# A change to a kernel

A Trainium2 kernel in raw Bass. Each change is traced through the code before it is run; then its result is given, and at the end why.

## The inputs

From the reference program:

~~~python
kernel_name = 'mk_seq_preln_d2_jaxref_r8_5d52ce'
~~~

The reference program's inputs, by name, type and shape:

~~~text
L0_attn_x: float32 [2, 512, 512]
L0_attn_wq: float32 [512, 512]
L0_attn_bq: float32 [512]
L0_attn_wk: float32 [512, 128]
L0_attn_bk: float32 [128]
L0_attn_wv: float32 [512, 128]
L0_attn_bv: float32 [128]
L0_ffn_w1: float32 [1376, 512]
L0_ffn_w2: float32 [1376, 512]
L0_ffn_w3: float32 [512, 1376]
L1_attn_W_in: float32 [2048, 512]
L1_attn_conv_w: float32 [1024, 4]
L1_attn_conv_b: float32 [1024]
L1_attn_Wx: float32 [64, 1024]
L1_attn_dt_ln_w: float32 [32]
L1_attn_b_ln_w: float32 [16]
L1_attn_c_ln_w: float32 [16]
L1_attn_Wdt: float32 [1024, 32]
L1_attn_dt_bias: float32 [1024]
L1_attn_A: float32 [1024, 16]
L1_attn_D_param: float32 [1024]
L1_attn_W_out: float32 [512, 1024]
L1_ffn_base_w: float32 [512, 512]
L1_ffn_base_b: float32 [512]
L1_ffn_A: float32 [64, 512]
L1_ffn_B: float32 [16, 512, 64]
L1_ffn_router_w: float32 [16, 512]
~~~

## The kernel

This version passes the check below. Parts that the changes do not touch are left out, as marked.

~~~python
import itertools
import math
from contextlib import ExitStack
import numpy as np
import concourse.bass as bass
from concourse import mybir
F32 = mybir.dt.float32
BF16 = mybir.dt.bfloat16
U32 = mybir.dt.uint32
ALU = mybir.AluOpType
ACT = mybir.ActivationFunctionType
AXX = mybir.AxisListType.X
P = 128
NB, S, E = 2, 512, 512
NT = NB * S // P
TS_ = S // P
# ... lines 17 to 24 left out
KROWS = PARTS * HD
HF = 1376
NH = -(-HF // P)
BLK = 64
EDGES_N = 15
W12, W3 = range(2)
PAIRS = [tuple(range(p, min(p + 2, NH))) for p in range(0, NH, 2)]
EARLY = [(W12, 0), (W3, 0), (W3, 1)]
LATE = [(W12, h) for h in range(1, NH)] + [(W3, k) for k in range(2, len(PAIRS))]
# ... lines 34 to 43 left out
TURN = [sum(v % 2 == u % 2 for v, _ in ORDER[:t]) for t, (u, i) in enumerate(ORDER)]
# ... lines 45 to 50 left out
def plan():
    step, turn, copies, gate_up, part = 1.55, 2.8, 3.5, 7.8, 0.97
    at_, pe = {}, 0.0
    after = lambda us: math.ceil(us / step)
# ... lines 55 to 72 left out
W3_BEFORE = {h: sum(len(PAIRS[k]) for m, k in LATE[:LATE.index((W12, h))] if m == W3) + 2 * min(h, 2) for h in range(1, NH)}
DI, NS, RK, KC = 1024, 16, 32, 4
DC = DI // P
SP_ = 80
NK = DC * NB
PER = NS // 2
NQ = NK * PER
BQ_ = DC * PER
POOL_P = (3, 7)
BY_POOL = [q for q in range(NQ) if q % PER in POOL_P]
RANK = [sum(p % PER not in POOL_P for p in range(q)) for q in range(NQ + 1)]
# ... lines 84 to 107 stand in the diff
WO_FROM, WO_STEP = (70, 145, 197, 236), (11, 11, 10, 5)
WO_AT = {}
for g, t in WO_TILES:
    for i, c in enumerate(WO_GROUPS[g][1]):
        WO_AT.setdefault(WO_FROM[g] + WO_STEP[g] * t + i, []).append((g, t, c))
ADD_AT = {}
for g, t in WO_TILES:
    ADD_AT.setdefault((WO_FROM[g] + WO_STEP[g] * t + len(WO_GROUPS[g][1]) + 1) // 2, []).append(TS_ * g + t)
NADD = len(WO_TILES) + TS_
NE, RR = 16, 64
LC = RR + NE
NF4 = np.array([-1.0, -0.6961928009986877, -0.5250730514526367, -0.39491748809814453, -0.28444138169288635,
# ... lines 120 to 140 left out
SIGNS = sign_args()
CONSTS = {}
def constants():
    at, parts = 0, []
    def put(name, a):
        nonlocal at
        full = np.zeros((P, a.shape[1]), np.float32)
        full[:a.shape[0]] = a
        CONSTS[name] = (at, a.shape[1])
        parts.append(full)
        at += a.shape[1]
    p = np.arange(P)
    put("ident", np.eye(P, dtype=np.float32))
    mean = np.zeros((SP_, SP_), np.float32)
# ... lines 155 to 164 stand in the diff
        t = f(ang).astype(np.float32)
        t = np.concatenate([t, t], 1).reshape(TS_, P, HD).transpose(1, 0, 2).reshape(P, TS_ * HD)
        put(name, t)
    put("iota", np.tile(np.arange(NE, dtype=np.float32), (P, 1)))
    put("edge_bias", np.tile(np.array([c for _, c in SIGNS], np.float32), (P, 1)))
    put("eps", np.full((P, 1), 1e-6, np.float32))
    put("one", np.ones((P, 1), np.float32))
    put("mhalf", np.full((P, 4), -0.5, np.float32))
    return np.concatenate(parts, 1)
CONST = constants()
def build(nc, x, cst, wqkv, bqkv, w1, w2, w3, w_in, conv, wx, lnw, wdt, acol, w_out, base_w, base_b, lora_a, lora_b, out):
    ctx = ExitStack()
    with ctx:
        sem = lambda name: ctx.enter_context(nc.semaphore(name))
        arena = ctx.enter_context(nc.sbuf_tensor("arena", [P, 53200], F32))
        psum = ctx.enter_context(nc.psum_tensor("psum", [P, 8 * BANK], F32))
        def at(off, n, rows=P):
            return arena[0:rows, off:off + n]
        def at16(off, n, rows=P):
            return arena[0:rows, off:off + n // 2].bitcast(BF16)
        def bank(b, n=1, rows=P):
            return psum[0:rows, b * BANK:(b + n) * BANK]
        X = at(0, NT * E).rearrange("p (i e) -> p i e", e=E)
        XNT = at(4096, EC * NB * S).rearrange("p (c t) -> p c t", c=EC)
        NCST = CONST.shape[1]
        C = at(8192, NCST)
        const = lambda name, rows=P: C[0:rows, CONSTS[name][0]:CONSTS[name][0] + CONSTS[name][1]]
        assert NCST <= 1408
        small = 9600
# ... lines 194 to 231 left out
        DQ = at(o, 2 * 2 * E).rearrange("p (k w e) -> p k w e", k=2, w=2); o += 4 * E
# ... lines 233 to 235 left out
        EACC = [at(39976, 2 * BANK), at(R0 + 11008, 2 * BANK)]
# ... lines 237 to 243 left out
        ETERM = at(o, 4 * BANK).rearrange("p (k n) -> p k n", k=2); o += 4 * BANK
        AM = at(o, RING * 4 * 16).rearrange("p (k q n) -> p k q n", k=RING, q=4); o += RING * 64
        assert o <= 53200, o
        U = at(R0, DC * NB * S).rearrange("p (b c t) -> p b c t", b=NB, c=DC)
        BR = at(R0 + 8192, NS * S).rearrange("p (n t) -> p n t", n=NS)
        CR = at(R0 + 16384, NS * S).rearrange("p (n t) -> p n t", n=NS)
        o = R0 + 24576
        DB = at(o, 4 * S).rearrange("p (k n t) -> p k n t", k=2, n=2); o += 4 * S
        CV = at(o, 2 * S).rearrange("p (k t) -> p k t", k=2)
        G = [at(o, 2 * S), at(o + 2 * S, 2 * S), at(39460, 2 * S)]; o += 4 * S
        assert o <= 39460
        GN = len(G)
# ... lines 256 to 266 stand in the diff
        HF_ = at(46504, HN * 2 * S).rearrange("p (k t) -> p k t", k=HN)
        DBP = at(49576, 2 * S).rearrange("p (n t) -> p n t", n=2)
        WU = at(46504, EC * DI).rearrange("p (c n) -> p c n", c=EC)
        WX = at(50600, DC * SP_).rearrange("p (c n) -> p c n", c=DC)
        GT = at(50600, S)
# ... lines 272 to 279 stand in the diff
        BF = at(R0, NE * RR * E // P).rearrange("p (c n) -> p c n", c=NE * RR // P)
        o = R0 + 8192
        BW = at(o, EC * E).rearrange("p (c n) -> p c n", c=EC); o += EC * E
        LA = at(o, EC * LC).rearrange("p (c n) -> p c n", c=EC); o += EC * LC
# ... lines 284 to 297 left out
        ld_x = [sem("ld_x0"), sem("ld_x1")]
        ld_const, ld_qkv, ld_w3, ld_scan, ld_wo, ld_moe = (
            sem(n) for n in ("ld_const", "ld_qkv", "ld_w3", "ld_scan", "ld_wo", "ld_moe"))
        ld_w12 = [sem("ld_w12_%d" % k) for k in range(4)]
        init_done = sem("init_done")
        ln_var, ln_rstd, ln_xn, ln_tr, ln_ev = (sem(n) for n in ("ln_var", "ln_rstd", "ln_xn", "ln_tr", "ln_ev"))
        qkv_done, rope_read, rope_done, v_done = (sem(n) for n in ("qkv_done", "rope_read", "rope_done", "v_done"))
        sk_ready, sk_tr, qt_ev = (sem(n) for n in ("sk_ready", "sk_tr", "qt_ev"))
        max_ps, max_read, ms_ready, mt_tr, mt_ev, ld_rows = (
            sem(n) for n in ("max_ps", "max_read", "ms_ready", "mt_tr", "mt_ev", "ld_rows"))
        st_ps, exp_done, pv_done, os_ev, et_tr, et_used, x_attn = (
            sem(n) for n in ("st_ps", "exp_done", "pv_done", "os_ev", "et_tr", "et_used", "x_attn"))
        am_done, w3_v, e_term, e_add, w3_dq, w3_tr, w3_ev, mark_done = (
            sem(n) for n in ("am_done", "w3_v", "e_term", "e_add", "w3_dq", "w3_tr", "w3_ev", "mark_done"))
        edge_done = [sem("edge_done_a"), sem("edge_done_b")]
        nf_v, dq_done, dq_tr, dq_ev, gu_ps, silu_done, ht_done, y_ps, x_ffn = (
            sem(n) for n in ("nf_v", "dq_done", "dq_tr", "dq_ev", "gu_ps", "silu_done", "ht_done", "y_ps", "x_ffn"))
# ... lines 315 to 323 stand in the diff
        dbp_done, da_done, dbu_done, scan_done, g_done, ysum, y_done = (
            sem(n) for n in ("dbp_done", "da_done", "dbu_done", "scan_done", "g_done", "ysum", "y_done"))
        abs_done = sem("abs_done")
        wo_ps, x_scan = sem("wo_ps"), sem("x_scan")
        lg_ps, lg_ev, lg_sub, lg_exp, route_done, z_done, z_tr, z_ev, out_ps, out_done, st_out = (
            sem(n) for n in ("lg_ps", "lg_ev", "lg_sub", "lg_exp", "route_done", "z_done", "z_tr", "z_ev", "out_ps",
                             "out_done", "st_out"))
        bias_done = sem("bias_done")
        dve_step, act_step, pool_step = sem("dve_step"), sem("act_step"), sem("pool_step")
        ROWS_LD = 2 * REP * 16
        class Steps:
            def __init__(self, eng, s):
                self.eng, self.s, self.n = eng, s, 0
            def step(self, ins):
                self.n += 1
                ins.then_inc(self.s, 1)
                return self.n
            def wait(self, n=None):
                self.eng.wait_ge(self.s, self.n if n is None else n)
        block = ctx.enter_context(nc.Block())
        V, A, G_, T = nc.vector, nc.scalar, nc.gpsimd, nc.tensor
# ... lines 345 to 365 left out
        def _(sp):
            xv = x.rearrange("(i p) e -> p i e", p=P)
            sp.dma_start(X[:, 0:TS_, :], xv[:, 0:TS_, :]).then_inc(ld_x[0], 16)
            sp.dma_start(C, cst).then_inc(ld_const, 16)
            sp.dma_start(WQ, wqkv.rearrange("(c p) n -> p c n", p=P)).then_inc(ld_qkv, 16)
            sp.dma_start(BQ, bqkv.broadcast_to([P, 768])).then_inc(ld_qkv, 16)
            sp.dma_start(X[:, TS_:NT, :], xv[:, TS_:NT, :]).then_inc(ld_x[1], 16)
            def load_w12(h):
                n = ht_rows(h)
                sp.dma_start(WR[0:n, h % RING, 0, :], w1[h * P:h * P + n, :]).then_inc(ld_w12[h % RING], 16)
                sp.dma_start(WR[0:n, h % RING, 1, :], w2[h * P:h * P + n, :]).then_inc(ld_w12[h % RING], 16)
# ... lines 377 to 381 left out
            for g in range(NG):
                sp.wait_ge(mt_ev, g + 1)
                for m in range(2):
                    for j in range(REP):
                        sp.dma_start(QT[KROWS + m:KROWS + m + 1, g % 4, j, :],
                                     MTS[REP * m + j:REP * m + j + 1, g % 2, :]).then_inc(ld_rows, 16)
            for h in range(RING, NH):
                sp.wait_ge(dq_done, 2 * (h - RING + 1))
                load_w12(h)
            sp.wait_ge(dq_done, 2 * NH)
            wi = w_in.rearrange("(c p) n -> p c n", p=P)
            sp.dma_start(WU, wi[:, :, 0:DI]).then_inc(ld_wu, 16)
            sp.dma_start(CP, conv.rearrange("(c p) n -> p c n", p=P)).then_inc(ld_scan, 16)
            sp.dma_start(WX, wx.rearrange("(c p) n -> p c n", p=P)).then_inc(ld_scan, 16)
            sp.dma_start(LW, lnw).then_inc(ld_scan, 16)
            sp.dma_start(WD, wdt).then_inc(ld_scan, 16)
# ... lines 398 to 410 stand in the diff
                    sp.dma_start(WO, wo[:, 4:8, :]).then_inc(ld_wo, 16)
                if k == 13:
                    sp.wait_ge(wo_ps, 2 * TS_)
                    sp.dma_start(WO, wo[:, 0:4, :]).then_inc(ld_wo, 16)
                    sp.dma_start(BF, lora_b.rearrange("(c p) n -> p c n", p=P)).then_inc(ld_moe, 16)
            sp.wait_ge(wo_ps, 3 * TS_)
            sp.dma_start(WO, wo[:, 4:8, :]).then_inc(ld_wo, 16)
            sp.wait_ge(dbu_done, RANK[NQ])
            sp.wait_ge(dbp_done, len(BY_POOL))
            sp.dma_start(BW, base_w.rearrange("(c p) n -> p c n", p=P)).then_inc(ld_moe, 16)
            sp.dma_start(LA, lora_a.rearrange("(c p) n -> p c n", p=P)).then_inc(ld_moe, 16)
            sp.dma_start(BB, base_b.broadcast_to([P, E])).then_inc(ld_moe, 16)
            ov = out.rearrange("(i p) e -> p i e", p=P)
            for i in range(NT):
                sp.wait_ge(out_done, i + 1)
                sp.dma_start(ov[:, i, :], X[:, i, :]).then_inc(st_out, 16)
            sp.wait_ge(st_out, 16 * NT)
        @block.vector
        def _(dve):
            own = Steps(dve, dve_step)
            def statistics(k, half):
# ... lines 432 to 434 left out
                else:
                    dve.wait_ge((None, x_attn, x_ffn, x_scan)[k],
# ... lines 437 to 441 left out
                for i in tiles:
                    own.wait(n - TS_ + 1 + i % TS_)
                    m = own.step(V.bn_aggr(MV[:, i, :], ST6[:, i, :]))
                own.wait(m)
                V.tensor_scalar(VARE[:, tiles[0]:tiles[0] + TS_], MV[:, tiles[0]:tiles[0] + TS_, 1], 1e-5, None,
                                ALU.add).then_inc(ln_var, 1)
            def normalise(k, tiles=range(NT)):
                for i in tiles:
                    if i % TS_ == 0:
                        dve.wait_ge(ln_rstd, 2 * k + i // TS_ + 1)
                    if NT * k + i >= 2:
                        dve.wait_ge(ln_tr, NT * k + i - 1)
                    V.tensor_scalar(XN[:, i % 2, :], X[:, i, :], MV[:, i, 0:1], RSTD[:, i:i + 1],
                                    ALU.subtract, ALU.mult).then_inc(ln_xn, 1)
# ... lines 456 to 465 left out
            def rope(i):
# ... lines 467 to 471 left out
                own.wait()
# ... lines 473 to 583 left out
            def edge(t):
                u, i = ORDER[t]
                unit, k, done = LATE[u], TURN[t], edge_done[u % 2]
# ... lines 587 to 598 left out
                else:
                    for w in range(2):
                        part = half_of(acc, w)
                        dve.wait_ge(done, 2 * k - 1 + w)
                        V.scalar_tensor_tensor(part, half_of(mark, w), step, part, ALU.mult, ALU.add).then_inc(done, 1)
            def scale_codes(h, acc):
                n, am = ht_rows(h), AM[0:ht_rows(h), h % RING]
                for w in range(2):
                    if h >= 2:
                        dve.wait_ge(dq_tr, 2 * (h - 2) + w + 1)
                    dst = DQ[0:n, h % 2, w].rearrange("p (b k) -> p b k", k=BLK)
                    src = acc[:, w].rearrange("p (b k) -> p b k", k=BLK)
# ... lines 611 to 619 left out
            def w3_finish(k, acc):
                per, at_ = P // (BLK // 2), 0
                for p in PAIRS[k]:
                    n = ht_rows(p)
                    nb = n // (BLK // 2)
                    src = acc[:, :, at_:at_ + n].rearrange("p g (b k) -> p g b k", k=BLK // 2)
                    dst = W3G[:, :, p * P:p * P + n].rearrange("p g (b k) -> p g b k", k=BLK // 2)
# ... lines 627 to 680 left out
            def convolve(j):
                b, c = divmod(j, DC)
                dve.wait_ge(u_ps, j + 1)
                if j >= 2:
                    dve.wait_ge(u_done, j - 1)
                ps, cv = bank(j % 2), CV[:, j % 2, :]
                own.step(V.tensor_scalar(cv, ps, CP[:, c, KC - 1:KC], CP[:, c, KC:KC + 1], ALU.mult, ALU.add))
                for lag in range(1, KC):
                    own.wait()
# ... lines 690 to 692 left out
                        own.step(ins)
                    else:
                        ins.then_inc(conv_done, 1)
            def scaled_rows(b):
# ... lines 697 to 712 stand in the diff
                V.tensor_tensor(D[k % 2], D[k % 2], bank(DT), ALU.add).then_inc(d_done, 1)
            def clear(b):
                V.memset(psum[:, b * BANK:b * BANK + 1], 0.0).then_inc(zero_done, 1)
            def times_b(q):
                if q % PER in POOL_P:
# ... lines 718 to 724 stand in the diff
                    dve.wait_ge(scan_done, RANK.index(r - 1))
                V.tensor_tensor(DB[:, r % 2], bank(0).unsqueeze(1).broadcast_to([P, 2, S]), BR[:, 2 * p:2 * p + 2, :], ALU.mult)\
                 .then_inc(dbu_done, 1)
            def scan(q):
                if q % PER in POOL_P:
                    dve.wait_ge(dbp_done, BY_POOL.index(q) + 1)
                    db = DBP
                else:
                    dve.wait_ge(dbu_done, RANK[q] + 1)
                    db = DB[:, RANK[q] % 2]
                dve.wait_ge(da_done, 2 * q + 2)
                if q >= HN:
                    dve.wait_ge(g_done, q - HN + 1)
                V.tensor_tensor_scan(HF_[:, q % HN, :], bank(2 + 2 * (q % 2), 2), db.rearrange("p n t -> p (n t)"), 0.0,
                                     ALU.mult, ALU.add).then_inc(scan_done, 1)
            def gate(k):
                b, c = divmod(k, DC)
                dve.wait_ge(ysum, PER * (k + 1))
                dve.wait_ge(gs_done, k + 1)
                V.tensor_tensor(U[:, b, c, :], bank(YS), GT, ALU.mult).then_inc(y_done, 1)
            def add_scan(a, i, ps):
                dve.wait_ge(wo_ps, a + 1)
# ... lines 747 to 769 stand in the diff
                    times_b(q + 1)
                scan(q)
                for a in ADD_AT.get(q, ()):
                    g, t = divmod(a, TS_)
                    add_scan(a, TS_ * WO_GROUPS[g][0] + t, bank(MISC))
                if k >= 1 and p == 1:
                    gate(k - 1)
                if k + 1 < NK and p == 3:
# ... lines 778 to 785 stand in the diff
            for t in range(TS_):
                add_scan(len(WO_TILES) + t, TS_ + t, bank(2 + t))
            statistics(3, 1)
            normalise(3, range(TS_, NT))
            dve.wait_ge(ld_moe, 64)
            dve.wait_ge(ln_xn, 4 * NT)
            V.tensor_tensor(X, X, BB.unsqueeze(1).broadcast_to([P, NT, E]), ALU.add).then_inc(bias_done, 1)
            dve.wait_ge(bias_done, 1)
            r8 = lambda q: R8[:, q, :]
            rb = lambda a, n: a.unsqueeze(2).broadcast_to([P, NT, n])
            dve.wait_ge(lg_ev, NT)
            own.step(V.tensor_reduce(r8(0), LG[:, :, RR:LC], AXX, ALU.max))
            own.wait()
            V.tensor_tensor(PB, LG[:, :, RR:LC], rb(r8(0), NE), ALU.subtract).then_inc(lg_sub, 1)
            dve.wait_ge(lg_exp, 1)
            own.step(V.reduce_sum(r8(1), PB, AXX))
            own.wait()
            own.step(V.reciprocal(r8(2), r8(1)))
            own.wait()
            own.step(V.tensor_tensor(OH1, PB, rb(r8(2), NE), ALU.mult))
            own.wait()
            for i in range(NT):
                own.step(V.max(V8[:, i, :], OH1[:, i, :]))
            for i in range(NT):
                own.wait()
                own.step(V.max_index(I8[:, i, :], V8[:, i, :], OH1[:, i, :]))
            own.wait()
            own.step(V.tensor_copy(IF, I8[:, :, 0:2]))
            own.step(V.tensor_tensor(r8(3), V8[:, :, 0], V8[:, :, 1], ALU.add))
            own.wait()
            own.step(V.tensor_scalar(r8(0), r8(3), 1e-6, None, ALU.add))
            own.wait()
            own.step(V.reciprocal(r8(1), r8(0)))
            own.wait()
            own.step(V.tensor_scalar(r8(2), r8(1), 0.5, None, ALU.mult))
            own.wait()
            own.step(V.tensor_tensor(ROUTE_W, V8[:, :, 0:2], rb(r8(2), 2), ALU.mult))
            iota = const("iota").unsqueeze(1).broadcast_to([P, NT, NE])
            for k, oh in enumerate((OH1, OH2)):
                own.wait()
                own.step(V.tensor_tensor(oh, iota, rb(IF[:, :, k], NE), ALU.is_equal))
                own.wait()
                own.step(V.tensor_tensor(oh, oh, rb(ROUTE_W[:, :, k], NE), ALU.mult))
            own.wait()
            own.step(V.tensor_tensor(PB, OH1, OH2, ALU.add))
            own.wait()
            def low_rank(i):
                if i >= 2:
                    dve.wait_ge(z_tr, i - 1)
                V.tensor_tensor(Z[:, i % 2], PB[:, i, :].unsqueeze(2).broadcast_to([P, NE, RR]),
                                LG[:, i, 0:RR].unsqueeze(1).broadcast_to([P, NE, RR]), ALU.mult).then_inc(z_done, 1)
# ... lines 837 to 844 left out
        def _(pool):
# ... lines 846 to 853 left out
            def sums(lo, hi):
                for s in range(lo, hi):
                    u, i = divmod(s, EDGES_N)
                    if i:
# ... lines 858 to 862 left out
                        dst = codes(EARLY[u]) if i == EDGES_N - 1 else acc
                        G_.tensor_tensor(dst, acc, like(ETERM[:, s % 2], EARLY[u]), ALU.add).then_inc(e_add, 1)
            def stack(g, part):
# ... lines 866 to 869 left out
                if part == 0:
# ... lines 871 to 876 left out
                    own.wait()
                    own.step(G_.tensor_tensor(RES, r, sk[:, :, :, 0, :], ALU.subtract))
                elif part == 1:
                    own.wait()
                    own.step(G_.tensor_copy(sk[:, :, :, 4, :], RES))
                    own.wait()
# ... lines 883 to 886 left out
                else:
                    for dst, src in ((1, 4), (3, 0), (5, 0)):
                        own.step(G_.tensor_copy(k[:, :, dst, :], k[:, :, src, :]))
                    own.wait()
                    own.step(G_.tensor_copy(q[:, :, :, 5, :], LO[:, :, 0:REP]))
                    own.wait()
                    G_.tensor_copy(k[:, :, 2, :], LO[:, :, REP]).then_inc(sk_ready, 1)
            def split_max(g):
# ... lines 895 to 898 left out
                own.wait()
# ... lines 900 to 914 left out
            def times_u(k):
                b, c = divmod(k, DC)
                pool.wait_ge(d_done, k + 1)
                pool.wait_ge(u_done, NK if k else 1)
                if k >= 2:
                    pool.wait_ge(dup_done, k - 1)
                G_.tensor_tensor(DU[:, k % 2, :], D[k % 2], U[:, b, c, :], ALU.mult).then_inc(du_done, 1)
# ... lines 922 to 928 stand in the diff
                else:
                    pool.wait_ge(u_ps, NK)
                G_.tensor_tensor(DBP, DU[:, k % 2, :].unsqueeze(1).broadcast_to([P, 2, S]), BR[:, 2 * p:2 * p + 2, :], ALU.mult)\
                  .then_inc(dbp_done, 1)
# ... lines 933 to 939 stand in the diff
                G_.tensor_tensor(G[q % GN], HF_[:, q % HN, :], CR[:, 2 * p:2 * p + 2, :].rearrange("p n t -> p (n t)"), ALU.mult)\
                  .then_inc(g_done, 1)
            times_u(0)
            pool_times_b(AHEAD[-1])
            for q in range(NQ):
                k, p = q // PER, q % PER
                times_c(q)
                if p == 3 and k + 1 < NK:
# ... lines 948 to 952 left out
        def _(act):
            own = Steps(act, act_step)
            def evac_ln(k, tiles=range(NT)):
                for i in tiles:
                    act.wait_ge(ln_tr, NT * k + i + 1)
# ... lines 958 to 977 left out
            def sign(s):
# ... lines 979 to 986 left out
                src = codes(unit)
                made[s] = own.step(A.activation(like(EMARK[:, s % 2], unit), src, ACT.Sign, scale=float(SIGNS[i][0]),
                                                bias=const("edge_bias", src.shape[0])[:, i:i + 1]))
            def signs(lo, hi):
                for s in range(lo, hi):
# ... lines 992 to 996 left out
                    own.wait(made[s])
                    if i == 0:
                        dst = EACC[u % 2]
                        if u >= 2:
                            act.wait_ge(e_add, (EDGES_N - 1) * (u - 1))
                    else:
                        dst = ETERM[:, s % 2]
# ... lines 1004 to 1007 left out
            def mark(t):
# ... lines 1009 to 1014 left out
                src = codes(unit)
                A.activation(like(MARK[:, t % NMARK], unit), src, ACT.Sign, scale=float(SIGNS[i][0]),
                             bias=const("edge_bias", src.shape[0])[:, i:i + 1]).then_inc(mark_done, 1)
            for n in range(-3, NG + 1):
                for t in range(TS_):
# ... lines 1020 to 1030 left out
                    if t == 0:
                        if n >= 1:
# ... lines 1033 to 1035 left out
                            A.activation(OS[:, (n - 1) % 2, :], bank(6), ACT.Copy).then_inc(os_ev, 1)
# ... lines 1037 to 1048 left out
            def silu(h, b):
# ... lines 1050 to 1053 left out
                A.activation(SG[0:n, b * S:b * S + S], bank(2 + b)[0:n], ACT.Silu).then_inc(silu_done, 1)
            def evac_w3(p):
                m = ht_rows(p)
                act.wait_ge(w3_tr, p + 1)
                A.activation(DQ3[0:m, p, :].rearrange("p (j q r) -> p j r q", j=2, r=2),
                             bank(p % 2)[0:m].rearrange("p (j r q) -> p j r q", j=2, r=2), ACT.Copy).then_inc(w3_ev, 1)
            for t in range(2, max(AT.values()) + 1):
# ... lines 1061 to 1068 left out
                for h in range(NH):
                    if t == AT.get(("copy_early", h)):
                        for p in W3_EARLY_AFTER[h]:
                            evac_w3(p)
                    for b in range(NB):
# ... lines 1074 to 1076 left out
            def silu_u(j):
                b, c = divmod(j, DC)
                act.wait_ge(conv_done, j + 1)
                A.activation(U[:, b, c, :], CV[:, j % 2, :], ACT.Silu).then_inc(u_done, 1)
            def squares(b):
# ... lines 1082 to 1089 stand in the diff
                act.wait_ge(ms_ps, b + 1)
# ... lines 1091 to 1124 stand in the diff
                    act.wait_ge(y_done, k)
                else:
                    act.wait_ge(ssm_ps, NB)
                A.activation(GT, bank(DT), ACT.Silu).then_inc(gs_done, 1)
                A.preload_act_table_set("natural_log_exp_and_others")
            def diagonal(k):
                if k:
                    act.wait_ge(ysum, PER * (k - 1) + 1)
                A.activation(DIAG, ident, ACT.Copy, scale=CP[:, k % DC, 6:7]).then_inc(diag_done, 1)
            def softplus(k, part):
                bias = CP[:, k % DC, 5:6]
                if part == 0:
# ... lines 1137 to 1139 left out
                    A.activation(D[k % 2], bank(DT), ACT.Relu, bias=bias).then_inc(mx_done, 1)
                    act.wait_ge(mx_done, k + 1)
                    A.activation(bank(DT), bank(DT), ACT.Abs, bias=bias).then_inc(abs_done, 1)
# ... lines 1143 to 1145 left out
                else:
                    own.wait()
                    A.activation(bank(DT), bank(DT), ACT.Ln, bias=const("one")).then_inc(sp_done, 1)
            def decay(q, h):
                k, n = q // PER, 2 * (q % PER) + h
# ... lines 1151 to 1154 left out
                    act.wait_ge(scan_done, q - 1)
                A.activation(psum[:, at_ + h:at_ + S], D[k % 2][:, h:S], ACT.Exp,
                             scale=AC[:, NS * (k % DC) + n:NS * (k % DC) + n + 1]).then_inc(da_done, 1)
            for j in range(NK):
                if j == DC:
# ... lines 1160 to 1170 stand in the diff
                        softplus(0, part)
                    diagonal(0)
                    act.wait_ge(zero_done, 1)
# ... lines 1174 to 1195 stand in the diff
                    A.preload_act_table_set("natural_log_exp_and_others")
                if k and p == 0:
                    silu_gate(k - 1)
                if k + 1 < NK and p == 2:
                    softplus(k + 1, 0)
                if k + 1 < NK and p == 3:
                    softplus(k + 1, 1)
                    softplus(k + 1, 2)
                if p == 5 and k + 1 < NK:
                    diagonal(k + 1)
            silu_gate(NK - 1)
            evac_ln(3)
            for i in range(NT):
                act.wait_ge(lg_ps, i + 1)
                A.activation(LG[:, i, :], bank(4 + i % 2)[:, 0:LC], ACT.Copy).then_inc(lg_ev, 1)
            act.wait_ge(lg_sub, 1)
            A.activation(PB, PB, ACT.Exp).then_inc(lg_exp, 1)
# ... lines 1213 to 1219 left out
        def _(pe):
            def transpose_ln(k, tiles=range(NT)):
                for i in tiles:
# ... lines 1223 to 1227 left out
                    mm.then_inc(ln_tr, 1)
# ... lines 1229 to 1248 left out
            def turn_stack(g, r):
# ... lines 1250 to 1252 left out
                dst = bank(7)[0:KROWS].bitcast(BF16)
# ... lines 1254 to 1338 left out
            def out_part(rng, i):
                k, (lo, hi) = NT * rng + i, Y_RANGES[rng]
                pe.wait_ge(ht_done, 2 * hi)
                pe.wait_ge(w3_ev, hi)
# ... lines 1343 to 1381 left out
            def to_u(j, part):
                b, c = divmod(j, DC)
                if j >= 2 and part == 0:
                    pe.wait_ge(conv_done, j - 1)
                for e in range(2 * part, 2 * part + 2):
                    mm = T.matmul(bank(j % 2), WU[:, e, c * P:c * P + P], XNT[:, e, b * S:b * S + S],
                                  start=(e == 0), stop=(e == EC - 1))
                if part:
                    mm.then_inc(u_ps, 1)
            def to_ssm(j):
                b, c = divmod(j, DC)
                pe.wait_ge(u_done, j + 1)
                mm = T.matmul(bank((5, YS)[b])[0:SP_], WX[:, c, :], U[:, b, c, :], start=(c == 0), stop=(c == DC - 1))
                if c == DC - 1:
                    mm.then_inc(ssm_ps, 1)
            def mean_square(b):
# ... lines 1398 to 1419 stand in the diff
                    pe.wait_ge(pn_done, b + 1)
                if k == 1:
                    pe.wait_ge(d_done, 1)
                if k >= 2:
                    pe.wait_ge(gs_done, k - 1)
                T.matmul(bank(DT), WD[:, c * P:c * P + P], PN[b][0:RK], start=True, stop=True).then_inc(dt_ps, 1)
            def copy_du(k):
                pe.wait_ge(du_done, k + 1)
                if k:
                    pe.wait_ge(dbu_done, RANK[PER * k])
# ... lines 1430 to 1448 stand in the diff
            def sum_states(q, h):
                k, p = q // PER, q % PER
                if h == 0:
                    pe.wait_ge(g_done, q + 1)
                    if q == 0:
                        pe.wait_ge(ss_ev, NB)
                    elif p == 0:
                        pe.wait_ge(y_done, k)
                    if p == 0:
                        pe.wait_ge(diag_done, k + 1)
                        T.matmul(bank(YS), DIAG, U[:, k // DC, k % DC, :], start=True, stop=False)
                mm = T.matmul(bank(YS), ident, G[q % GN][:, h * S:h * S + S], start=False, stop=(p == PER - 1 and h == 1))
                if h:
                    mm.then_inc(ysum, 1)
            def to_gate(k, e):
# ... lines 1464 to 1470 left out
                mm = T.matmul(bank(DT), WG[:, k % 2, e, :], XNT[:, e, b * S:b * S + S], start=(e == 0), stop=(e == EC - 1))
                if e == EC - 1:
                    mm.then_inc(g_ps, 1)
            def out_scan(b, t, c, ps, first, last):
                mm = T.matmul(ps, U[:, b, c, t * P:t * P + P], WO[:, c % 4, :], start=first, stop=last)
                if last:
                    mm.then_inc(wo_ps, 1)
            def out_group(g, t, c):
                b, cs = WO_GROUPS[g]
                if c == cs[0]:
                    if t == 0:
                        pe.wait_ge(ld_wo, 16 * (g + 1))
# ... lines 1483 to 1490 stand in the diff
            for q in range(NQ + LAG):
                k, p = q // PER, q % PER
                for h in range(2):
                    u = 2 * q + h
                    if p == PER - 2 and h == 0 and k + 1 < NK:
                        copy_du(k + 1)
                    if q >= LAG:
                        sum_states(q - LAG, h)
                    if q < NQ and p == 1 and h == 0 and k + 1 < NK:
                        delta_in(k + 1)
# ... lines 1501 to 1510 stand in the diff
            pe.wait_ge(wo_ps, len(WO_TILES))
            pe.wait_ge(y_done, NK)
            pe.wait_ge(gs_done, NK)
            transpose_ln(3, range(2))
            for i, c in itertools.product(range(TS_), WO_REST):
                if i == 0 and c == WO_REST[0]:
                    pe.wait_ge(y_done, NK - 1)
                if i == 0 and c == WO_REST[-1]:
                    pe.wait_ge(y_done, NK)
                out_scan(1, i, c, bank(2 + i), c == WO_REST[0], c == WO_REST[-1])
            transpose_ln(3, range(2, NT))
            pe.wait_ge(x_scan, NADD)
# ... lines 1523 to 1589 left out
~~~

## The check

Each version is built for the chip and then run in the instruction-level simulator with its race detector on. The run must end, and the outputs must be finite and agree with the reference within bounds. A version can fail by a data race, a semaphore race, a deadlock, NaN or inf, wrong values, a read of memory that it has not written, or a refusal by the build. The simulator fills memory that was never written with NaN and refuses most reads of bytes that still belong to an earlier tile.

## Change 1, to the kernel above

~~~diff
--- before.py
+++ after.py
@@ -84,24 +84,6 @@
 AHEAD = {q - (2 if q % BQ_ == PER - 1 else 4): q for q in BY_POOL}
 LAG = 2
 GATE_U = (9, 10, 11, 13)
-FRONT = NS + 2
-ROW_J = {j: range(4 * (j - DC - 4), 4 * (j - DC - 4) + 4) for j in range(DC + 4, NK)}
-ROWS = []
-def rows():
-    r = [[("B", b, n) for n in range(NS)] for b in range(NB)]
-    c = [[("C", b, n) for n in range(NS)] for b in range(NB)]
-    ROWS.extend(r[0] + c[0])
-    for n in range(0, NS, 2):
-        ROWS.extend(r[1][n:n + 2] + c[1][n:n + 2])
-rows()
-ROW = {row: i for i, row in enumerate(ROWS)}
-ROW_AT = {}
-for i, row in enumerate(ROWS):
-    if row[1] == 0 and i >= FRONT:
-        ROW_AT.setdefault(i - FRONT, []).append(i)
-    elif row[1] == 1:
-        j, f = divmod(i - 2 * NS, 4)
-        ROW_AT.setdefault(2 * (BQ_ - PER) + 3 + int(3.1 * j + 0.8 * f), []).append(i)
 WO_GROUPS = [(0, (0, 1, 2, 3)), (0, (4, 5, 6, 7)), (1, (0, 1, 2, 3)), (1, (4, 5))]
 WO_REST = (6, 7)
 WO_TILES = [(g, t) for g in range(len(WO_GROUPS)) for t in range(TS_)]
@@ -155,10 +137,6 @@
     for a, n in ((0, RK), (RK, NS), (64, NS)):
         mean[a:a + n, a:a + n] = 1.0 / n
     put("mean", mean)
-    pick = np.zeros((SP_, NS), np.float32)
-    for part in range(3):
-        pick[32 * part:32 * part + NS] = np.eye(NS)
-    put("pick", pick)
     freq = (1.0 / 10000.0 ** (np.arange(0, HD, 2, dtype=np.float32) / np.float32(HD))).astype(np.float32)
     ang = np.arange(S, dtype=np.float32)[:, None] * freq[None, :]
     for name, f in (("cos", np.cos), ("sin", np.sin)):
@@ -256,11 +234,10 @@
         D = [at(40484, S), at(52321, S)]
         WG = at(41000, 2 * EC * P).rearrange("p (k c n) -> p k c n", k=2, c=EC)
         WO = at(42024, 4 * E).rearrange("p (c n) -> p c n", c=4)
-        SS, SQ, RMS, RES2 = (at(42024 + S * k, S, SP_) for k in range(4))
-        WB = at16(42024 + S, 2 * S, SP_).rearrange("p (k t) -> p k t", k=2)
+        SS, SQ, RMS = (at(42024 + S * k, S, SP_) for k in range(3))
+        ROWS = nc.dram_tensor("rows", (NB, 2, NS, S), F32, kind="Internal").ap()
         DU = at(44072, 2 * S).rearrange("p (k t) -> p k t", k=2)
         PN = [at(45096, S, SP_), at(45096 + S, S, SP_)]
-        BS = at16(46120, S, SP_)
         AC = at(46376, P)
         HN = 3
         HS = at(46504, HN * 2 * S).rearrange("p (k n t) -> p k n t", k=HN, n=2)
@@ -272,8 +249,6 @@
         CP = at(51240, DC * 7).rearrange("p (c n) -> p c n", n=7)
         LW = at(51296, 1, SP_)
         WD = at(51297, DI, RK)
-        CS = at16(52833, S, SP_)
-        PICK = at16(small + 144, NS * P, SP_).rearrange("p (n m) -> p n m", n=NS)
         MISC, YS, DT = 1, 6, 7
         DIAG = C[:, CONSTS["cos"][0]:CONSTS["cos"][0] + P]
         assert CONSTS["sin"] == (CONSTS["cos"][0] + P // 2, P // 2)
@@ -315,9 +290,8 @@
         u_ps, conv_done, u_done, g_ps, gs_done, ssm_ps, ss_ev, sq_done, ms_ps, rr_done, pn_done = (
             sem(n) for n in ("u_ps", "conv_done", "u_done", "g_ps", "gs_done", "ssm_ps", "ss_ev", "sq_done",
                              "ms_ps", "rr_done", "pn_done"))
-        pick_done, cs_done, bs_done, row_ps, row_ev, zero_done = (
-            sem(n) for n in ("pick_done", "cs_done", "bs_done", "row_ps", "row_ev", "zero_done"))
-        hi_done, res_done, mid_done, diag_done = (sem(n) for n in ("hi_done", "res_done", "mid_done", "diag_done"))
+        zero_done, diag_done, st_rows = (sem(n) for n in ("zero_done", "diag_done", "st_rows"))
+        ld_b, ld_c = ([sem("ld_%s%d" % (x, p)) for p in range(PER)] for x in "bc")
         dt_ps, sp_done, mx_done, d_done, du_done, dup_done = (
             sem(n) for n in ("dt_ps", "sp_done", "mx_done", "d_done", "du_done", "dup_done"))
         ld_wu, ld_ac, ld_wg = sem("ld_wu"), sem("ld_ac"), [sem("ld_wg0"), sem("ld_wg1")]
@@ -398,13 +372,43 @@
             sp.wait_ge(w3_tr, NH)
             sp.dma_start(AC, acol).then_inc(ld_ac, 16)
             wo = w_out.rearrange("(c p) n -> p c n", p=P)
+            def spread(buf, p, b, x, done):
+                rows = ROWS[b, x, 2 * p:2 * p + 2, :].rearrange("n t -> (n t)").unsqueeze(0)
+                sp.dma_start(buf[:, 2 * p:2 * p + 2, :].rearrange("p n t -> p (n t)"), rows.broadcast_to([P, 2 * S])).then_inc(done[p], 16)
+            def put_rows(b):
+                sp.wait_ge(pn_done, b + 1)
+                for x, a in enumerate((RK, 64)):
+                    sp.dma_start(ROWS[b, x], PN[b][a:a + NS]).then_inc(st_rows, 16)
+                sp.wait_ge(st_rows, 32 * (b + 1))
+            def next_rows(p):
+                q = BQ_ - PER + p
+                if q in BY_POOL:
+                    sp.wait_ge(dbp_done, BY_POOL.index(q) + 1)
+                else:
+                    sp.wait_ge(dbu_done, RANK[q] + 1)
+                spread(BR, p, 1, 0, ld_b)
+                sp.wait_ge(g_done, q + 1)
+                spread(CR, p, 1, 1, ld_c)
             for k in range(NK):
+                if k == 2:
+                    put_rows(0)
+                    for p in range(PER):
+                        spread(BR, p, 0, 0, ld_b)
+                        if p:
+                            spread(CR, p - 1, 0, 1, ld_c)
+                    spread(CR, PER - 1, 0, 1, ld_c)
+                if k == DC + 1:
+                    for p in range(PER - 2):
+                        next_rows(p)
                 if k >= 2:
                     sp.wait_ge(g_ps, k - 1)
                 c = k % DC
                 sp.dma_start(WG[:, k % 2], wi[:, :, DI + c * P:DI + c * P + P]).then_inc(ld_wg[k % 2], 16)
+                if k == DC + 1:
+                    for p in range(PER - 2, PER):
+                        next_rows(p)
                 if k == 4:
-                    sp.wait_ge(cs_done, NB)
+                    put_rows(1)
                     sp.dma_start(WO, wo[:, 0:4, :]).then_inc(ld_wo, 16)
                 if k == 10:
                     sp.wait_ge(wo_ps, TS_)
@@ -697,16 +701,6 @@
                 dve.wait_ge(rr_done, b + 1)
                 dve.wait_ge(ss_ev, b + 1)
                 V.scalar_tensor_tensor(PN[b], SS, LW[:, 0:1], RMS, ALU.mult, ALU.mult).then_inc(pn_done, 1)
-            def split(b, part):
-                x, last = divmod(part, 2)
-                dst, a = ((BS, RK), (CS, 64))[x]
-                src, hi, mid, res = (t[a:a + NS] for t in (PN[b], WB[:, 0], WB[:, 1], RES2))
-                if last:
-                    dve.wait_ge(mid_done, NB * b + x + 1)
-                    V.tensor_tensor(dst[64:64 + NS], res, mid, ALU.subtract).then_inc((bs_done, cs_done)[x], 1)
-                else:
-                    dve.wait_ge(hi_done, NB * b + x + 1)
-                    V.tensor_tensor(res, src, hi, ALU.subtract).then_inc(res_done, 1)
             def delta(k):
                 dve.wait_ge(mx_done, k + 1)
                 dve.wait_ge(sp_done, k + 1)
@@ -718,7 +712,7 @@
                     return
                 k, p, r = q // PER, q % PER, RANK[q]
                 if k % DC == 0:
-                    dve.wait_ge(row_ev, ROW["B", k // DC, 2 * p + 1] + 1)
+                    dve.wait_ge(ld_b[p], 16 * (k // DC + 1))
                 if p == 0:
                     dve.wait_ge(dup_done, k + 1)
                 if r >= 2:
@@ -747,23 +741,15 @@
                 if a >= TS_:
                     dve.wait_ge(x_scan, a - TS_ + 1)
                 V.tensor_tensor(X[:, i, :], X[:, i, :], ps, ALU.add).then_inc(x_scan, 1)
-            dve.wait_ge(ln_tr, 3 * NT)
-            own.step(V.memset(CS, 0.0))
-            own.step(V.memset(BS, 0.0))
-            own.wait()
-            V.tensor_copy(PICK, const("pick", SP_).unsqueeze(2).broadcast_to([SP_, NS, P])).then_inc(pick_done, 1)
             clear(3)
             for j in range(NK):
                 convolve(j)
                 if j == DC + 1:
                     scaled_rows(0)
-                for part in {DC + 2: (0,), DC + 3: (1, 2), DC + 4: (3,)}.get(j, ()):
-                    split(0, part)
+                    clear(5)
                 if j == NK - 2:
                     delta(0)
             times_b(0)
-            dve.wait_ge(row_ev, FRONT)
-            clear(5)
             for q in range(NQ):
                 k, p = q // PER, q % PER
                 if q + 1 < NQ:
@@ -778,8 +764,6 @@
                     delta(k + 1)
                 if q == 12:
                     scaled_rows(1)
-                if 13 <= q < 21 and q % 2:
-                    split(1, (q - 13) // 2)
             statistics(3, 0)
             gate(NK - 1)
             normalise(3, range(TS_))
@@ -922,7 +906,7 @@
             def pool_times_b(q):
                 k, p, i = q // PER, q % PER, BY_POOL.index(q)
                 if k % DC == 0:
-                    pool.wait_ge(row_ev, ROW["B", k // DC, 2 * p + 1] + 1)
+                    pool.wait_ge(ld_b[p], 16 * (k // DC + 1))
                 pool.wait_ge(du_done, k + 1)
                 if i:
                     pool.wait_ge(scan_done, BY_POOL[i - 1] + 1)
@@ -933,7 +917,7 @@
             def times_c(q):
                 k, p = q // PER, q % PER
                 if k % DC == 0:
-                    pool.wait_ge(row_ev, ROW["C", k // DC, 2 * p + 1] + 1)
+                    pool.wait_ge(ld_c[p], 16 * (k // DC + 1))
                 pool.wait_ge(scan_done, q + 1)
                 if q >= GN:
                     pool.wait_ge(ysum, q - GN + 1)
@@ -1082,8 +1066,6 @@
                 act.wait_ge(ssm_ps, b + 1)
                 if b:
                     act.wait_ge(pn_done, b)
-                    act.wait_ge(cs_done, b)
-                    act.wait_ge(bs_done, b)
                 A.activation(SQ, bank((5, YS)[b])[0:SP_], ACT.Square).then_inc(sq_done, 1)
                 A.activation(SS, bank((5, YS)[b])[0:SP_], ACT.Copy).then_inc(ss_ev, 1)
             def root(b):
@@ -1091,34 +1073,6 @@
                 own.step(A.activation(RMS, bank((DT, MISC)[b])[0:SP_], ACT.Ln, bias=const("eps", SP_)))
                 own.wait()
                 A.activation(RMS, RMS, ACT.Exp, scale=-0.5).then_inc(rr_done, 1)
-            def split(b, part):
-                x, last = divmod(part, 2)
-                dst, a = ((BS, RK), (CS, 64))[x]
-                src, hi, mid, res = (t[a:a + NS] for t in (PN[b], WB[:, 0], WB[:, 1], RES2))
-                if last:
-                    act.wait_ge(res_done, NB * b + x + 1)
-                    A.activation(dst[32:32 + NS], res, ACT.Copy)
-                    A.activation(mid, res, ACT.Copy).then_inc(mid_done, 1)
-                else:
-                    if x == 0:
-                        act.wait_ge(pn_done, b + 1)
-                        act.wait_ge(pick_done, 1)
-                    if b:
-                        act.wait_ge(row_ps, 2 * NS)
-                    A.activation(dst[0:NS], src, ACT.Copy)
-                    A.activation(hi, src, ACT.Copy).then_inc(hi_done, 1)
-            def row(i):
-                kind, b, n = ROWS[i]
-                q = BQ_ - PER + n // 2
-                act.wait_ge(row_ps, i + 1)
-                if b and kind == "C":
-                    act.wait_ge(g_done, q + 1)
-                elif b and q in BY_POOL:
-                    act.wait_ge(dbp_done, BY_POOL.index(q) + 1)
-                elif b:
-                    act.wait_ge(dbu_done, RANK[q] + 1)
-                A.activation((BR if kind == "B" else CR)[:, n, :], bank(4 + i % 2 if i < FRONT else MISC), ACT.Copy)\
-                 .then_inc(row_ev, 1)
             def silu_gate(k):
                 act.wait_ge(g_ps, k + 1)
                 if k:
@@ -1160,11 +1114,7 @@
                     squares(0)
                 if j == DC + 1:
                     root(0)
-                for i in ROW_J.get(j, ()):
-                    row(i)
                 silu_u(j)
-                for part in {DC + 1: (0,), DC + 2: (1, 2), DC + 3: (3,)}.get(j, ()):
-                    split(0, part)
                 if j == NK - 3:
                     A.preload_act_table_set("natural_log_exp_and_others")
                     for part in range(3):
@@ -1174,22 +1124,14 @@
                     act.wait_ge(ld_ac, 16)
                     for h in range(2):
                         decay(0, h)
-            for i in range(ROW_J[NK - 1][-1] + 1, FRONT):
-                row(i)
             A.preload_act_table_set("natural_log_exp_and_others")
-            act.wait_ge(row_ev, FRONT)
             act.wait_ge(zero_done, 2)
             for q in range(1, NQ):
                 k, p = q // PER, q % PER
                 for h in range(2):
                     decay(q, h)
-                for u in (2 * q - 4, 2 * q - 3):
-                    for i in ROW_AT.get(u, ()):
-                        row(i)
                 if q == 1:
                     squares(1)
-                if 12 <= q < 20 and q % 2 == 0:
-                    split(1, (q - 12) // 2)
                 if q == 11:
                     A.preload_act_table_set("natural_log")
                     root(1)
@@ -1398,22 +1340,6 @@
                 pe.wait_ge(sq_done, b + 1)
                 pe.wait_ge(ss_ev, b + 1)
                 T.matmul(bank((DT, MISC)[b])[0:SP_], const("mean", SP_), SQ, start=True, stop=True).then_inc(ms_ps, 1)
-            def row(i):
-                kind, b, n = ROWS[i]
-                if i == 0:
-                    pe.wait_ge(pick_done, 1)
-                if n == 0:
-                    pe.wait_ge(cs_done if kind == "C" else bs_done, b + 1)
-                if 2 <= i < FRONT:
-                    pe.wait_ge(row_ev, i - 1)
-                elif i == FRONT:
-                    pe.wait_ge(conv_done, NK)
-                elif i == 2 * NS:
-                    pe.wait_ge(x_scan, TS_)
-                elif i > FRONT:
-                    pe.wait_ge(row_ev, i)
-                T.matmul(bank(4 + i % 2 if i < FRONT else MISC), PICK[:, n, :], CS if kind == "C" else BS,
-                         start=True, stop=True).then_inc(row_ps, 1)
             def delta_in(k):
                 b, c = divmod(k, DC)
                 if k == 0 or k == DC:
@@ -1430,19 +1356,13 @@
                 T.matmul(bank(0), ident, DU[:, k % 2, :], start=True, stop=True).then_inc(dup_done, 1)
             for j in range(NK):
                 to_u(j, 0)
-                for i in ROW_J.get(j, ())[0:2]:
-                    row(i)
                 to_u(j, 1)
                 if j:
                     to_ssm(j - 1)
                 if j == DC:
                     mean_square(0)
-                for i in ROW_J.get(j, ())[2:]:
-                    row(i)
                 if j == DC + 3:
                     delta_in(0)
-            for i in range(ROW_J[NK - 1][-1] + 1, FRONT):
-                row(i)
             pe.wait_ge(conv_done, NK - 1)
             copy_du(0)
             to_ssm(NK - 1)
@@ -1483,8 +1403,6 @@
                         pe.wait_ge(y_done, DC * b + cs[-1] + 1)
                     if g == 0 and t == 0:
                         pe.wait_ge(rr_done, NB)
-                    elif g == 1 and t == 0:
-                        pe.wait_ge(row_ev, len(ROWS))
                     else:
                         pe.wait_ge(x_scan, TS_ * g + t)
                 out_scan(b, t, c, bank(MISC), c == cs[0], c == cs[-1])
@@ -1501,10 +1419,8 @@
                     if q < NQ and u % NS in GATE_U:
                         to_gate(k, GATE_U.index(u % NS))
                     if u == 20:
-                        pe.wait_ge(row_ev, 2 * NS)
+                        pe.wait_ge(conv_done, NK)
                         mean_square(1)
-                    for i in ROW_AT.get(u, ()):
-                        row(i)
                     for g, t, c in WO_AT.get(u, ()):
                         out_group(g, t, c)
             pe.wait_ge(scan_done, NQ)
~~~

### Trace

1. Hunks in order.
- Tables: `FRONT`, `ROW_J`, `ROWS`, `ROW`, `ROW_AT` go; constant `pick` goes.
- Buffers: `RES2`, `WB`, `BS`, `CS`, `PICK` go; `SS, SQ, RMS` stay at 42024..43560; DRAM `ROWS` (2,2,16,512) F32 arrives.
- Semaphores: eight go; `st_rows`, `ld_b[8]`, `ld_c[8]` arrive.
- SP: `spread`, `put_rows`, `next_rows`, called at k = 2, 4 and 9.
- DVE: `split`, memsets, `PICK` copy and two waits go; `clear(5)` moves under `j == DC + 1`; `times_b` waits `ld_b`.
- Pool: waits `ld_b`, `ld_c`.
- ACT: `split`, `row` and their waits go; `squares` loses two waits.
- PE: `row` goes; `out_group` loses a branch; u == 20 waits `conv_done`.

2. Constants. With `pick` gone, `cos` follows `mean`, and `sin` still follows `cos`, so the `DIAG` assertion holds. C shrinks and the `NCST <= 1408` bound loosens. Seventeen semaphores replace eight; the printed names total well under the 256 the Trainium skill gives.

3. `put_rows(0)`. SP waits `pn_done` 1, which DVE raises on the write of `PN[0]` (rows 0..79). It stores partitions 16..31 and 64..79 as [16, 512] into `ROWS[0, 0]` and `ROWS[0, 1]`; shapes match. Each adds 16, and the wait is `32 * (b + 1)` = 32, so both full counts are in. The Trainium skill says two DMAs on one queue are unordered and that the full completion count is the ordering; this wait supplies it before any `spread` reads DRAM. For b = 1 the wait is 64, and the b = 1 stores are issued only after 32 was reached.

4. `spread`. Source: two contiguous 512-rows flattened to [1, 1024] and broadcast to [P, 1024]; a DMA source may repeat. Destination: `BR[:, 2p:2p+2, :]`, 1024 contiguous words on 128 partitions, dim 0 being the partition. fp32 to fp32, so no cast is asked of HWDGE. `bqkv.broadcast_to([P, 768])` has the same form.

5. Are BR and CR free at `pn_done` 1, earlier than the old row copies? `pn_done` 1 needs `rr_done` 1, from `ms_ps` 1, from `mean_square(0)`. PE issues that at j = DC after `to_u(8)`, which uses the second half of XNT, so the FFN and the LN transposes are behind it. SP itself has passed `dq_done` 2·NH and `w3_tr` NH. U ends at R0+8192 and DB starts at R0+24576, so no scan buffer overlaps the two. The base R0 is in left-out lines, but the offsets are relative to it.

6. Readers, batch 0. `times_b(0)` waits `ld_b[0]` 16, and non-Pool p each wait their own. Pool p = 3 and 7 wait `ld_b[3]` and `ld_b[7]` in `pool_times_b`. `times_c(p)` waits `ld_c[p]` 16. For k = 1..7 the same engine already waited on that p. One DMA per semaphore is in flight, so 16 means that DMA.

7. Batch 1 overwrite. `next_rows(p)` has q = 56 + p, the last batch-0 use. p = 0: `dbu_done` RANK[56]+1 counts `times_b(56)` itself. p = 3: q = 59 is in BY_POOL, and `dbp_done` index+1 counts it. CR waits `g_done` q+1. These follow the earlier `ld_b`/`ld_c` waits for 16, so the second increment cannot meet them. Readers at q = 64 + p wait 32.

8. Can SP at k = 9 hang? It needs WG(0..8) issued: k = 8 needs `g_ps` 7, gate 6. `next_rows(0..5)` needs up to `g_done` 62, i.e. q = 61. What blocks DVE before that? It looks one ahead: `times_b(64)` is issued at q = 63, before `scan(63)`, and wants `ld_b[0]` 32. BR 0 was sent after `times_b(56)`, far earlier. So `scan(63)` proceeds.

9. Next SP waits `g_ps` 8: gate 7's last matmul is at u = 125, q = 62, ahead of any batch-1 row. Then `next_rows(6)` needs `g_done` 63 and `next_rows(7)` `g_done` 64, both batch 0. Pool's look-ahead is `AHEAD[63]` = 67 and `AHEAD[69]` = 71. q = 67 needs `ld_b[3]` 32, sent after `g_done` 59 and `dbp_done` for 59; q = 71 needs `ld_b[7]` 32, sent after `g_done` 63 for the preceding CR 6. WG(9) is first wanted at u = 153. No cycle appears.

10. k = 4: SP has `g_ps` 3 (q about 22); `pn_done` 2 comes from `scaled_rows(1)` at q = 12, so it arrives. WO (42024..44072) then covers SS, SQ and RMS. DVE read SS and RMS before `pn_done` 2, and PE read SQ before `ms_ps` 2, hence before `rr_done` 2. WO is first needed at u = 70.

11. `clear(5)` at j = 9. Bank 5 holds batch 0's ssm sums. ACT's Square read precedes `sq_done`, the Copy read raises `ss_ev`; `scaled_rows(0)` waits `rr_done` 1 (through `sq_done`) and `ss_ev` 1 just before the memset. Batch 1 sums go to YS, and the row matmuls that used banks 4 and 5 are gone. `decay` writes from column h, so the zero in column 0 stays. ACT still waits `zero_done` 2 before q = 1. The earlier wait for 1 is met by `clear(3)`, first in DVE's FIFO.

12. `clear(3)` lost the `ln_tr` 3·NT wait ahead of it. Do LN transposes use bank 3? Their bank lines are left out; but `transpose_ln(3, range(2))` is preceded by `y_done` NK and `gs_done` NK, which free banks 6 and 7, and is followed by writes to banks 2..5, which points to 6 and 7. FFN accesses to bank 3 precede `x_ffn`, which `statistics(2)` waits on. The rest of what that wait guarded was the removed memsets and PICK copy.

13. MISC (bank 1). Convolve reads of j = 15 are covered by `conv_done` NK at u = 20 before `mean_square(1)`. Group 0, t = 0 waits `rr_done` 2. Group 1, t = 0 now falls to `x_scan` 4, the evacuation of the previous tile; the removed row wait had rows alone to guard.

14. `squares(1)` rewrites SQ and SS after `pn_done` 1. The dropped `cs_done` and `bs_done` guarded WB, which overlay SQ and RMS and no longer exists. `root(1)` writes RMS later on the same engine.

15. Tail: BW, LA and BB overwrite after `dbu_done` RANK[NQ] and `dbp_done` all, which imply every `ld_b` DMA landed and was read. Values: full fp32 rows replace a three-part bf16 split, so accuracy does not drop.

16. Riskiest new access: the batch-1 `spread` into BR and CR. It is closed by `sp.wait_ge(dbu_done, RANK[q] + 1)` or its `dbp_done` twin and `sp.wait_ge(g_done, q + 1)`. No fault is found in the printed lines; what remains is the hidden LN bank and the builder's acceptance of the internal DRAM tensor. A pass is forecast.

Verdict before the run: it passes the check (chance of passing: 86 in 100).

### Result

The version failed with a data race.

~~~text
RaceCondition: Single-core race (core 0)
WRITE(arena) without proper synchronization with prior op READ(arena) which is Activation instruction #574, but this WRITE is only synchronized with Activation instructions through #573.
Prior Instruction I-5937 : ACT Activation wait:S[conv_done]>=16 out=[dt.float32@arena_set+18448:[[53200, 128], [1, 512]]] in=[dt.float32@arena_set+37904:[[53200, 128], [1, 512]], 0, 1, 0] func=ActivationFunctionType.Silu  update:S[u_done]++1
Current Instruction I-4058 :  PL TensorTensor wait:S[scan_done]>=1 out=[dt.float32@arena_set+37392:[[53200, 128], [1, 1024]]] in=[dt.float32@arena_set+46504:[[53200, 128], [1, 1024]], dt.float32@arena_set+27152:[[53200, 128], [1, 1024]]] op=AluOpType.mult  update:S[g_done]++1
~~~

## Trying a fix

Pool's `times_c(0)` writes G[0], 37392 to 38416, while ACT's `silu_u(15)` may still read CV[:, 1] at 37904. `CV = at(o, 2 * S)` does not advance `o`, so G[0] lies on both CV slots. `scan_done` 1 does not order that read: ACT issues `decay(0, h)` at j = NK - 3, before the last two `silu_u`, and DVE's scan never waits for `u_done` 16. The old wait in `times_c(0)` for `row_ev` 18 did: C row 1 has index 17, and ACT copied rows 16 and 17 after `silu_u(15)`. Replacing it by `ld_c[p]`, with DVE's `row_ev` wait ahead of the scans removed as well, lost the order. Pool must wait for `u_done` NK before its first G write. `times_u(0)` waits only for 1; raising that would hold back DU, which needs no such order.

~~~diff
--- before.py
+++ after.py
@@ -919,4 +919,6 @@
                 if k % DC == 0:
                     pool.wait_ge(ld_c[p], 16 * (k // DC + 1))
+                if q == 0:
+                    pool.wait_ge(u_done, NK)
                 pool.wait_ge(scan_done, q + 1)
                 if q >= GN:
~~~

The sixteenth `u_done` comes from the named Silu itself, so both CV reads end before G[0] is written. `silu_u(15)` depends on `conv_done` 16 and work ahead of it, none of which needs `times_c(0)`, so no cycle is added. G[1] and G[2] lie off CV, and the WU overlays are ordered by `dup_done` and `u_ps`. What remains is another order that the row semaphores carried unseen, perhaps in the batch-1 loads, which the first run did not reach. Chance of passing: 85 in 100.

The patched version passed the check.

The run confirms that `u_done` NK before the first write of `G[0]` ends the race, and that the simulator finds no second fault; the patched version was not run on a chip. The patch cures the fault and keeps the whole change. It holds `times_c(0)`, and the Pool work queued behind it, until `silu_u(15)` is done. A `u_done` wait on DVE ahead of `scan(0)` would serve too, but would also hold the scan.

## Why change 1 failed

The deciding rule is the message's and the Trainium skill's: engines run independently, and unsynchronised access to one memory is a real hazard. Before the change DVE also waited `row_ev` FRONT = 18 before the scans, so two waits protected `G[0]`, both resting on ACT's in-order queue. PE gives no substitute, since `to_ssm(15)` comes after `copy_du(0)`. A chip could overwrite CV before it is read; how often is not run.

The trace in hindsight. Step 6 took `times_c(p)` only as a reader of CR: "`times_c(p)` waits `ld_c[p]` 16". It never asked what else the replaced `row_ev` wait ordered, nor which bytes `G[0]` holds. Step 5's "no scan buffer overlaps the two" tested BR and CR only; no step visited the G and CV overlap. Step 11 treated the moved `clear(5)` but left the `dve.wait_ge(row_ev, FRONT)` beside it unexamined. Step 16's riskiest access was therefore the wrong one.

The printed lines sufficed: `CV` and `G` are both built at `o`, and the removed `for i in range(ROW_J[NK - 1][-1] + 1, FRONT)` stood on ACT after the `silu_u` loop. The counts rechecked in steps 2, 7, 8, 9 and 10 hold, and the patched version passed with them unchanged. Step 14 has a false detail that did not decide the run: `WB = at16(42024 + S, 2 * S, SP_)` is 2·S bf16 elements, so 512 words, and it overlay SQ alone, not RMS. Step 3 has another: `RK` is 32, so the first store takes partitions 32..47 of `PN[0]`, not 16..31; the shapes still match.

To carry over. When a change removes a wait on an engine's semaphore, or replaces it with another wait, list every earlier instruction of that in-order engine that the old wait also covered. Check the bytes that the waiting instruction, and any ordered behind it, writes against those that the listed instructions read or write, and the bytes it reads against those that they write, aliases included; in PSUM, between two engines, compare bank and quadrant instead of bytes, reads against reads too.
